# A change to a kernel

A Trainium2 kernel in raw Bass for eight cores. Each change is traced through the code before it is run; then its result is given, and at the end why.

## The inputs

From the reference program:

~~~python
kernel_name = 'mk_macaron_d2_jaxref_r8_055f7f'
~~~

The reference program's inputs, by name, type and shape, before any split over the cores:

~~~text
L0_attn_x: float32 [4, 512, 128]
L0_attn_w_qkv: float32 [128, 384]
L0_attn_w_proj: float32 [128, 128]
L0_attn_b_proj: float32 [128]
L0_ffn_g1: float32 [128]
L0_ffn_Wq: float32 [128, 128]
L0_ffn_Wdkv: float32 [128, 64]
L0_ffn_Wuk: float32 [64, 128]
L0_ffn_Wuv: float32 [64, 128]
L0_ffn_Wo: float32 [128, 128]
L0_ffn_g2: float32 [128]
L0_ffn_gate_w: float32 [128, 8]
L0_ffn_w1: float32 [8, 128, 256]
L0_ffn_w2: float32 [8, 256, 128]
L1_attn_ln1_g: float32 [4, 128]
L1_attn_ln1_b: float32 [4, 128]
L1_attn_Wq: float32 [4, 128, 256]
L1_attn_bq: float32 [4, 256]
L1_attn_Wk: float32 [4, 128, 256]
L1_attn_bk: float32 [4, 256]
L1_attn_w_g: float32 [4, 256, 1]
L1_attn_Wp: float32 [4, 256, 256]
L1_attn_bp: float32 [4, 256]
L1_attn_Wf: float32 [4, 256, 128]
L1_attn_bf: float32 [4, 128]
L1_attn_ln2_g: float32 [4, 128]
L1_attn_ln2_b: float32 [4, 128]
L1_attn_W1: float32 [4, 128, 512]
L1_attn_b1: float32 [4, 512]
L1_attn_W2: float32 [4, 512, 128]
L1_attn_b2: float32 [4, 128]
L1_ffn_Wr: float32 [8, 128]
L1_ffn_Wqkv: float32 [8, 128, 384]
L1_ffn_Wo: float32 [8, 128, 128]
~~~

## The kernel

This version passes the check below. Parts that the changes do not touch are left out, as marked.

~~~python
from contextlib import ExitStack
import numpy as np
import concourse.bass as bass
from concourse import mybir
P = 128
BATCHES = 4
CORES = 8
B = 1
N = 512
D = 128
NT = N // P
TILES = B * NT
H = 16
HD = D // H
QUADS = H // 4
# ... lines 16 to 20 left out
DEPTH = 4
ADIM = 256
HID = 512
MEXP = 8
MK = 64
ROT = 64
# ... lines 27 to 35 left out
        self.sem, self.per = sem, per
# ... lines 37 to 40 left out
        self.eng, self.sem, self.n = eng, sem, 0
# ... lines 42 to 78 left out
def keep_clock(pe, k, bank, n):
    for _ in range(n):
        pe.matmul(bank[:, :], k.blank[:, 0:P], k.blank[:, :], start=True, stop=True)
def load_table(act, k, function):
    act.activation(k.unread[:, :], k.ident[:, 0:1], function)
def open_buffers(nc, ctx, k):
    def sb(name, shape, dt=F32):
        return ctx.enter_context(nc.sbuf_tensor(name, shape, dt))
    k.x = sb("x", [P, TILES, D])
    k.y = sb("y", [P, TILES, D])
    k.ident = sb("ident", [P, P])
# ... lines 90 to 93 left out
    k.centre = sb("centre", [P, P])
    k.w_qkv_in = sb("w_qkv_in", [P, 3 * D])
    k.w_mla = sb("w_mla", [P, 3 * D])
    k.w_mla_out = sb("w_mla_out", [P, D])
    k.att_router = sb("att_router", [P, 3 * D + MEXP])
    k.w_att, k.router_raw = k.att_router[:, 0:3 * D], k.att_router[:, 3 * D:3 * D + MEXP]
    k.w_att_out = sb("w_att_out", [P, D])
# ... lines 101 to 105 left out
    k.router_rows = sb("router_rows", [MEXP, P])
    k.w_qkv = sb("mosa_w_qkv", [P, MEXP, 3 * D])
    k.w_rot = sb("mosa_w_rot", [P, MEXP, 2, ROT])
    k.w_out = sb("mosa_w_out", [P, MEXP, D])
    k.w_vT = sb("mosa_w_vT", [P, MEXP, D])
    k.rope = sb("rope", [P, NT, P])
    k.rope_rest = sb("rope_rest", [P, NT, P])
    k.rope_parts = sb("rope_parts", [P, 3, NT, P], BF16)
    k.router = sb("router", [P, MEXP])
    k.select = sb("select", [3 * R8, MEXP // 2, P], BF16)
    k.count = sb("count", [P, MEXP, MK], BF16)
# ... lines 117 to 124 stand in the diff
    k.values_ps, k.values_sb = (ctx.enter_context(nc.semaphore(n)) for n in ("value_weights_ps", "value_weights_sb"))
    k.ident_ok, k.blank_ok, k.ones_made, k.masks_made, k.masks_ok = (ctx.enter_context(nc.semaphore(n)) for n in (
        "ident_made", "blank_made", "ones_made", "masks_set", "masks_made"))
    k.router_ps, k.router_sb, k.order_made, k.rope_made = (ctx.enter_context(nc.semaphore(n)) for n in (
        "router_ps", "router_sb", "order_made", "rope_parts_made"))
    k.att_scaled, k.att_folded = (ctx.enter_context(nc.semaphore(n)) for n in ("att_weights_scaled", "att_weights_ps"))
    k.bank = [ctx.enter_context(nc.psum_tensor(f"bank{i}", [P, 512], F32)) for i in range(8)]
class Raw:
    pass
def open_raw(nc, ctx, k):
    def sb(name, shape):
        return ctx.enter_context(nc.sbuf_tensor(f"raw_{name}", shape, F32))
# ... lines 137 to 140 left out
    w.wq = sb("wq", [P, D])
    w.g1 = sb("g1", [P, 1])
def open_attention(nc, ctx, k):
    def sb(name, shape, dt=F32):
# ... lines 145 to 151 stand in the diff
    with ExitStack() as ctx:
        take = Semaphores(nc, ctx, k)
        consts = take("consts_made")
        with Part(k) as block:
            @block.sync
            def _(sp):
                sp.dma_start(w.g1[:, :], a["L0_ffn_g1"].rearrange("(p o) -> p o", o=1)).then_inc(k.mla_in, 16)
                sp.dma_start(w.wdkv[:, :], a["L0_ffn_Wdkv"]).then_inc(k.mla_in, 16)
                sp.dma_start(w.wq[:, :], a["L0_ffn_Wq"]).then_inc(k.mla_in, 16)
                leave(sp, k)
            @block.scalar
            def _(act):
                act.dma_start(k.x[:, :, :], a["L0_attn_x"].rearrange("b (t p) d -> p (b t) d", p=P)).then_inc(k.x_in, 16)
                act.dma_start(w.wukv[:, 0:D], a["L0_ffn_Wuk"]).then_inc(k.mla_in, 16)
                act.dma_start(w.wukv[:, D:2 * D], a["L0_ffn_Wuv"]).then_inc(k.mla_in, 16)
# ... lines 167 to 170 left out
            def _(pool):
                pool.memset(k.ident[:, :], 0.0).then_inc(consts, 1)
                pool.memset(k.blank[:, :], 0.0).then_inc(k.blank_ok, 1)
                pool.wait_ge(consts, 1)
                pool.affine_select(out=k.ident[:, :], in_=k.ident[:, :], compare_op=ALU.not_equal, fill=1.0,
# ... lines 176 to 182 stand in the diff
                dve.memset(k.kT[:, :, :, :], 0.0)
                dve.wait_ge(k.ident_ok, 1)
                dve.tensor_scalar(k.centre[:, :], k.ident[:, :], 1.0 / D, None, ALU.subtract)
                leave(dve, k)
# ... lines 187 to 192 left out
def make_masks(pool, k):
    pool.wait_ge(k.ident_ok, 1)
    pool.tensor_copy(k.identb[:, :], k.ident[:, :]).then_inc(k.masks_ok, 1)
    pool.memset(k.mask_wide[:, :], 0.0).then_inc(k.masks_made, 1)
    pool.wait_ge(k.masks_made, 1)
    pool.affine_select(out=k.mask_wide[:, N - P:N], in_=k.mask_wide[:, N - P:N], compare_op=ALU.is_ge, fill=NEG,
# ... lines 199 to 204 stand in the diff
        self.scaled, self.ps, self.evac, self.done = (ctx.enter_context(nc.semaphore(n)) for n in (
# ... lines 206 to 218 stand in the diff
        sp.dma_start(k.w_out[:, :, :], a["L1_ffn_Wo"].rearrange("e d j -> d e j")).then_inc(k.mosa_in, 16)
        sp.dma_start(k.rope[:, :, :], a["rope"].rearrange("(t p) j -> p t j", p=P)).then_inc(k.mosa_in, 16)
    def dve_scale(self, dve):
        w = self.k.raw
        dve.wait_ge(self.k.mla_in, 16 * 5)
        dve.tensor_scalar(w.wdkv[:, :], w.wdkv[:, :], w.g1[:, 0:1], None, ALU.mult).then_inc(self.scaled, 1)
        dve.tensor_scalar(w.wq[:, :], w.wq[:, :], w.g1[:, 0:1], HD ** -0.5, ALU.mult, ALU.mult).then_inc(self.scaled, 1)
        dve.wait_ge(self.ps, 1)
        dve.tensor_copy(w.wdkvT[:, :], self.k.bank[6][0:64, 0:P]).then_inc(self.evac, 1)
    def dve_evacuate(self, dve):
        k = self.k
        dve.wait_ge(self.ps, 2)
        dve.tensor_copy(k.w_mla[:, 0:D], k.bank[4][:, 0:D]).then_inc(self.done, 1)
        dve.wait_ge(self.ps, 3)
        dve.tensor_copy(k.w_mla[:, D:3 * D], k.bank[3][:, 0:2 * D]).then_inc(self.done, 1)
    def pe(self, pe):
# ... lines 235 to 237 left out
        pe.matmul(k.bank[6][0:64, 0:P], w.wdkv[:, :], k.centre[:, :], start=True, stop=True).then_inc(self.ps, 1)
        pe.wait_ge(self.scaled, 2)
        pe.matmul(k.bank[4][:, 0:D], k.centre[:, :], w.wq[:, :], start=True, stop=True).then_inc(self.ps, 1)
# ... lines 241 to 244 left out
        pe.wait_ge(self.done, 2)
def attention(nc, k, name, causal, fold=None, a=None):
    with ExitStack() as ctx:
        take = Semaphores(nc, ctx, k)
        def sb(n, shape, dt=F32):
            return ctx.enter_context(nc.sbuf_tensor(f"{name}_{n}", shape, dt))
        def sem(n):
            return take(f"{name}_{n}")
        def signal(n, per):
            return Signal(sem(n), per)
        w_in, w_out = (k.w_mla, k.w_mla_out) if causal else (k.w_att, k.w_att_out)
# ... lines 256 to 263 left out
        hi = sb("hi", [P, NT, 2, D], BF16)
        q_parts, k_parts, v_ones, kT = k.q_parts, k.k_parts, k.v_ones, k.kT
        qT_max = sb("qT_max", [P, QUERY_BUFS, N], BF16)
        qT = sb("qT", [P, 2, 2, N], BF16)
        rowmax = sb("rowmax", [P, H, NT])
# ... lines 269 to 275 stand in the diff
        TQ = bank[0][:, 0:256].bitcast(BF16)
        TK = bank[0][:, 256:512].bitcast(BF16)
        S1 = [bank[1], bank[2], bank[7]]
        AV = bank[3]
        S2 = [bank[4], bank[5], bank[6]]
        X = bank[0]
        XT = [bank[7], bank[0]]
# ... lines 283 to 289 stand in the diff
            rounds += [[(j, 2, 0)] for j in range(2)]
            key_order = (0, 1, 3, 2)
        else:
            at = {kt: 512 * kt for kt in range(NT)}
            rounds = [[(j, kt, 0)] for kt in range(NT) for j in range(2)]
            key_order = tuple(range(NT))
        R = len(rounds)
        PAIRS = H // 2
        def q_from(kt):
            return P * kt if causal else 0
# ... lines 300 to 312 left out
        split = [sem(f"split_{i}") for i in range(QUADS)]
        HEAD_GROUPS = tuple(slice(4 * i, 4 * i + 4) for i in range(QUADS))
        parts_placed = [sem(f"parts_placed_{i}") for i in range(QUADS)]
        first_q, first_keys = sem("first_queries_sb"), sem("first_keys_sb")
        turned_max = signal("turned_max", PAIRS)
        k_sb = signal("k_sb", PAIRS)
        max_ps = signal("max_ps", PAIRS * 2 * NT)
        max_read = signal("max_read", PAIRS * 2 * NT)
        max_part = signal("max_part", 3 * PAIRS)
        max_rows = signal("max_rows", PAIRS)
        turned_q = signal("turned_q", PAIRS)
        q_sb = signal("q_sb", PAIRS)
# ... lines 325 to 337 stand in the diff
            max_behind, q_out = 0, 1.0
            av, last_av, av_step, av_out, turn_o = 3.5, 3.0, 1.0, 3.2, 6.8
        else:
            first_score, score, turn_ahead, out_behind, out_step, turn_q = 13.2, 13.8, 9.0, 0.4, 0.5, 11.5
# ... lines 342 to 344 left out
        for p in range(PAIRS):
            first = 8 * p
            turning = max(first - turn_ahead, -2 + 4.5 * p)
# ... lines 348 to 353 left out
            if p < len(HEAD_GROUPS) - 2:
                timed.append((first + 7.2, ("place", p + 2)))
            scores = first + (score if p else first_score)
            timed += [(scores + r * 8 / R, ("score", p, r)) for r in range(R)]
            timed += [(scores + (r + 1) * 8 / R, ("select", p, r)) for r in range(R)]
        for g in range(QUADS):
            last = 8 * (2 * g + 1) + score
            ends = [last + (r + 1) * 8 / R for kt in key_order
                    for r in range(R) if (1, kt) in [c[:2] for c in rounds[r]]]
            final = g == QUADS - 1
            if final:
# ... lines 365 to 370 stand in the diff
        steps = [("x_turned",), ("qkv",)] + steps + [("end",)]
        in_x = ("x_turned", "turn_max") if causal else ("x_turned", "turn_max", "turn_q")
        in_s2 = [s for s in steps if s[0] == "score" or causal and s[0] == "turn_q"]
        place_s2 = {s: i for i, s in enumerate(in_s2)}
        def run(eng, does):
            last = None
            for s in steps:
                if s[0] in does:
                    does[s[0]](0, *s[1:], **({"x_was": last} if s[0] in in_x and does is PE_DOES else {}))
                if s[0] in in_x:
                    last = s
        PE_DOES = {}
        def wait_x_free(eng, x_was):
            if x_was is None:
                return
            kind, at = x_was[0], x_was[1:]
            if kind == "x_turned":
                eng.wait_ge(xT_sb.sem, 2)
            elif kind == "turn_max":
                if at[0] == 0:
                    eng.wait_ge(first_q, 1)
                else:
                    eng.wait_ge(k_sb.sem, k_sb(0, at[0]))
            elif kind == "turn_q":
                eng.wait_ge(q_sb.sem, at[0] + 1)
# ... lines 396 to 414 left out
        def s2_bank(*step):
            return S2[place_s2[step] % 3]
        def wait_s2_free(eng, *step):
            i = place_s2[step] - 3
            if i < 0:
                return
            was = in_s2[i]
            if was[0] == "turn_q":
# ... lines 423 to 428 stand in the diff
            @block.sync
            def _(sp):
                enter(sp, k)
                clear_used(sp, nc, k)
                if fold:
                    fold.load(sp, a)
                leave(sp, k)
            @block.gpsimd
            def _(pool):
# ... lines 438 to 447 left out
                def max_rows_step(b, p):
                    hs = slice(2 * p, 2 * p + 2)
                    def rows(i):
                        return q_parts[:, :, hs, 48 + i].rearrange("p t h -> p h t")
                    wait_apart(max_read, max_read(b, 8 * (p + 1)))
                    pool.tensor_copy(rows(0), rowmax[:, hs, :]).then_inc(max_part.sem, 1)
                    pool.wait_ge(max_part.sem, max_part(b, 3 * p + 1))
                    pool.tensor_tensor(nm_rest[:, hs, :], rowmax[:, hs, :], rows(0), ALU.subtract).then_inc(max_part.sem, 1)
                    pool.wait_ge(max_part.sem, max_part(b, 3 * p + 2))
                    pool.tensor_copy(rows(1), nm_rest[:, hs, :]).then_inc(max_part.sem, 1)
                    pool.wait_ge(max_part.sem, max_part(b, 3 * p + 3))
                    pool.tensor_tensor(rows(2), nm_rest[:, hs, :], rows(1), ALU.subtract).then_inc(max_rows.sem, 1)
                def select_step(b, p, r):
# ... lines 461 to 464 left out
                    first, last = at[kts[0]] // P, at[kts[-1]] // P
                    own = blocks[:, first:last + 1:max(last - first, 1), :]
# ... lines 467 to 469 left out
                if fold:
                    make_masks(pool, k)
                pool.wait_ge(parts_placed[0], 1)
                place(pool, 1)
# ... lines 474 to 480 stand in the diff
                    pool.wait_ge(s_scale, 3)
                    for t in range(NT):
                        pool.tensor_scalar(k.y[:, t, :], k.x[:, t, :], mv[:, t, 0:1], scale[:, 0, t:t + 1],
# ... lines 484 to 490 stand in the diff
            @block.scalar
            def _(act):
                if not fold:
                    load_table(act, k, ACT.Exp)
                enter(act, k)
                def x_turned_step(b):
                    for i in range(2):
                        act.wait_ge(xT_ps.sem, xT_ps(b, i + 1))
                        act.copy(xT[:, N // 2 * i:N // 2 * (i + 1)], XT[i][:, 0:N // 2]).then_inc(xT_sb.sem, 1)
                def qkv_step(b):
                    for t in range(NT):
# ... lines 502 to 504 left out
                        act.mul(hi[:, t, :, :].rearrange("p s d -> p (s d)"), QK[t][:, 0:2 * D],
                                scale[:, 1, t:t + 1]).then_inc(hi_sb.sem, 1)
                    if fold:
# ... lines 508 to 514 stand in the diff
                        act.wait_ge(turned_max.sem, turned_max(b, p + 1))
                        if p >= QUERY_BUFS:
                            act.wait_ge(max_ps.sem, max_ps(b, 8 * (p - QUERY_BUFS + 1)))
                        ins = act.copy(qT_max[:, p % QUERY_BUFS, :], TQ[:, :])
# ... lines 519 to 523 left out
                    if i == 1 and p >= KEY_BUFS:
                        act.wait_ge(score_ps.sem, score_ps(b, R * (p - KEY_BUFS + 1)))
# ... lines 526 to 529 left out
                def score_step(b, p, r):
                    n, g = R * p + r, p // 2
                    act.wait_ge(score_ps.sem, score_ps(b, n + 1))
                    if r == 0 and p % 2 == 0 and g >= 2:
                        act.wait_ge(av_ps.sem, av_ps(b, g - 1))
                    j, kt = rounds[r][0][:2]
                    w = sum(N - q_from(c[1]) for c in rounds[r])
                    act.activation(probs[:, g % 2, 2 * (p % 2) + j, at[kt]:at[kt] + w], s2_bank("score", p, r)[:, 0:w],
# ... lines 538 to 555 stand in the diff
            @block.vector
            def _(dve):
                def variances(i, tiles):
                    for t in tiles:
# ... lines 560 to 562 left out
                    for t in tiles:
# ... lines 564 to 568 left out
                    dve.tensor_scalar(var[:, 1, own], mv[:, own, 1], 1.0 + 1e-6 if causal else 1.0,
                                      1e-6 * eps if causal else eps, ALU.mult, ALU.add).then_inc(s_var, 1)
                enter(dve, k)
                dve.wait_ge(k.x_in, 16)
# ... lines 573 to 594 left out
                def max_step(b, p, i, j):
# ... lines 596 to 600 left out
                    if causal:
                        if n >= 4:
                            dve.wait_ge(max_read.sem, max_read(b, n - 3))
                        dve.tensor_tensor_reduce(k.masked[:, n % 4, 0:keys(t)], S1[n % 3][:, 0:keys(t)], k.mask_wide[:, N - keys(t):N],
                                                 1.0, NEG, ALU.add, ALU.max, row).then_inc(max_read.sem, 1)
                    else:
                        dve.tensor_reduce(row, S1[n % 3][:, 0:keys(t)], AX.X, ALU.max).then_inc(max_read.sem, 1)
                def turn_q_step(b, p):
                    dve.wait_ge(turned_q.sem, turned_q(b, p + 1))
# ... lines 610 to 631 stand in the diff
                        tok = (k.y if causal else k.x)[:, 2 * i:2 * i + 2, :]
                        dve.tensor_tensor(tok, END_P[i][:, 0:N // 2].rearrange("p (t d) -> p t d", t=2), tok, ALU.add)
                run(dve, {"max": max_step, "turn_q_out": turn_q_step,
                          "o_out": o_step, "end": end})
                leave(dve, k)
            @block.tensor
            def _(pe):
                enter(pe, k)
                def x_turned_step(b, x_was):
                    pe.wait_ge(k.x_in, 16)
# ... lines 642 to 674 left out
                def max_step(b, p, i, j):
# ... lines 676 to 684 left out
                    if n >= 3:
                        pe.wait_ge(max_read.sem, max_read(b, n - 2))
# ... lines 687 to 698 left out
                def score_step(b, p, r):
# ... lines 700 to 702 left out
                    wait_s2_free(pe, "score", p, r)
                    for j, kt, col in rounds[r]:
                        w = N - q_from(kt)
                        out = s2_bank("score", p, r)
                        ins = pe.matmul(out[:, col:col + w], kT[:, p % KEY_BUFS, j, P * kt:P * kt + P],
                                        qT[:, buf, p % 2, q_from(kt):N], start=True, stop=True)
                    ins.then_inc(score_ps.sem, 1)
                def av_step(b, g, kt):
# ... lines 711 to 760 stand in the diff
                run(pe, PE_DOES)
def split_in_three(eng, done, base, parts, rest, whole):
    eng.tensor_copy(parts[0], whole).then_inc(done, 1)
    eng.wait_ge(done, base + 1)
    eng.tensor_tensor(rest, whole, parts[0], ALU.subtract).then_inc(done, 1)
    eng.wait_ge(done, base + 2)
    eng.tensor_copy(parts[1], rest).then_inc(done, 1)
    eng.wait_ge(done, base + 3)
    eng.tensor_tensor(parts[2], rest, parts[1], ALU.subtract).then_inc(done, 1)
ORDER_MADE = 11
def make_order(pool, k):
# ... lines 772 to 779 left out
    for e2 in range(2):
        own = k.select[0:R8, :, MK * e2:MK * e2 + MK]
        pool.affine_select(out=own, in_=own, compare_op=ALU.not_equal, fill=1.0, base=-e2,
                           pattern=[[-2, MEXP // 2], [0, MK]], channel_multiplier=1).then_inc(made, 1)
# ... lines 784 to 810 left out
def experts(nc, k, a, name):
    with ExitStack() as ctx:
        take = Semaphores(nc, ctx, k)
        def sb(n, shape, dt=F32):
            return ctx.enter_context(nc.sbuf_tensor(f"{name}_{n}", shape, dt))
        def sem(n):
            return take(f"{name}_{n}")
# ... lines 818 to 821 left out
        HALVES, HT, HN = 2, NT // 2, N // 2
# ... lines 823 to 843 left out
        bank = k.bank
# ... lines 845 to 853 left out
        with Part(k) as block:
# ... lines 855 to 885 left out
            def _(act):
# ... lines 887 to 892 left out
                if name == "moe1":
                    act.wait_ge(k.router_ps, 1)
                    act.copy(k.router[:, :], bank[3][:, 0:MEXP]).then_inc(k.router_sb, 1)
                for i in range(HALVES):
                    act.wait_ge(s_hps, i + 1)
                    act.mul(hT[:, HN * i:HN * i + HN], T[i][:, 0:HN], g2[:, 0:1]).then_inc(s_hsb, 1)
# ... lines 899 to 909 left out
            def _(dve):
# ... lines 911 to 933 left out
                dve.tensor_tensor(away[:, :, :], logits[:, :, 0:EXPERTS],
                                  best[:, :, 0:1].to_broadcast([P, NT, EXPERTS]), ALU.subtract).then_inc(s_away, 1)
# ... lines 936 to 1037 left out
def rope_table():
    half = ROT // 2
# ... lines 1040 to 1044 left out
def mosa(nc, k, name, make_rot, out=None, stored=None):
    with ExitStack() as ctx:
        take = Semaphores(nc, ctx, k)
        def sb(n, shape, dt=F32):
            return ctx.enter_context(nc.sbuf_tensor(f"{name}_{n}", shape, dt))
        def sem(n):
            return take(f"{name}_{n}")
        E = MEXP
        PAIRS = E // 2
        ROUNDS = MK // 8
        TAKEN = -1.0
        R = R8
        GROUP = E // 2 * MK
        HALVES, HT, HN = 2, NT // 2, N // 2
# ... lines 1059 to 1093 left out
        probs = sb("probs", [P, PAIRS, MK])
# ... lines 1095 to 1098 left out
        bank = k.bank
        HT_PS, LOGIT, GATE = (bank[0], bank[1]), bank[2], bank[6]
# ... lines 1101 to 1103 left out
        TURNS, SWAPPED, RESTS, V = bank[4], bank[5], bank[6], bank[7]
# ... lines 1105 to 1125 left out
        with Part(k) as block:
# ... lines 1127 to 1139 left out
            def _(pool):
# ... lines 1141 to 1153 left out
                pool.tensor_copy(gate_part[0:R, :], gate[:, :]).then_inc(s_parts, 1)
                pool.wait_ge(s_parts, 1)
                pool.tensor_tensor(gate_rest[:, :], gate[:, :], gate_part[0:R, :], ALU.subtract).then_inc(s_parts, 1)
# ... lines 1157 to 1159 left out
                pool.tensor_tensor(gate_part[2 * R:3 * R, :], gate_rest[:, :], gate_mid[:, :], ALU.subtract).then_inc(s_parts, 1)
# ... lines 1161 to 1214 left out
            def _(dve):
                own = Chain(dve, steps)
                enter(dve, k)
                for i in range(HALVES):
                    tiles = range(HT * i, HT * i + HT)
# ... lines 1220 to 1230 left out
                def normed(t):
                    return dve.tensor_scalar(k.y[:, t, :], k.x[:, t, :], mv[:, t, 0:1], rstd[:, t:t + 1],
                                             ALU.subtract, ALU.mult)
# ... lines 1234 to 1247 left out
                for r in range(ROUNDS):
                    src = GATE[0:R, :] if r == 0 else work[:, (r - 1) % 2, :]
# ... lines 1250 to 1278 left out
                for g in range(2):
                    first, second = (slice(ROT * g + ROT // 2 * i, ROT * g + ROT // 2 * (i + 1)) for i in range(2))
# ... lines 1281 to 1320 left out
            def _(pe):
# ... lines 1322 to 1396 left out
                for e in range(E):
                    half = slice(MK * (e % 2), MK * (e % 2) + MK)
# ... lines 1399 to 1414 left out
                for e in range(E):
                    g, own = e // (E // 2), slice(MK * (e % (E // 2)), MK * (e % (E // 2)) + MK)
                    rows, half = slice(ROT * g, ROT * g + ROT), slice(MK * (e % 2), MK * (e % 2) + MK)
                    at = MK * (e % (E // 2) // 2)
# ... lines 1419 to 1430 left out
                for i in range(PAIRS):
                    for e2 in range(2):
                        rows = slice(MK * e2, MK * e2 + MK)
# ... lines 1434 to 1441 left out
                for e in range(E):
                    i, half = e // 2, slice(MK * (e % 2), MK * (e % 2) + MK)
                    h, at = i // (PAIRS // 2), D * (i % (PAIRS // 2))
# ... lines 1445 to 1476 left out
def open_additive(nc, ctx, k):
    w = k.add = Additive()
    def sb(name, shape, dt=F32):
        return ctx.enter_context(nc.sbuf_tensor(f"add_{name}", shape, dt))
# ... lines 1481 to 1494 left out
    w.rows = sb("rows", [P, DEPTH, 2 + D])
# ... lines 1496 to 1500 left out
    w.vectors_in, w.weights_in, w.mlp_in, w.scaled, w.biases, w.bpf_made = (
        ctx.enter_context(nc.semaphore(f"add_{n}")) for n in (
            "vectors_in", "weights_in", "mlp_in", "scaled", "biases_made", "bpf_made"))
    w.vecs_ps, w.bias_ps, w.wp_ps, w.sides_ps, w.wpf_ps, w.joined_ps, w.rows_ps = (
        ctx.enter_context(nc.semaphore(f"add_{n}_ps")) for n in ("vecs", "bias", "wp", "sides", "wpf", "joined", "rows"))
    w.vecs_sb, w.bias_sb, w.wpT_sb, w.sides_sb, w.wpf_sb, w.joined_sb, w.rows_sb = (
        ctx.enter_context(nc.semaphore(f"add_{n}_sb")) for n in (
            "vecs", "bias", "wpT", "sides", "wpf", "joined", "rows"))
def load_additive(sp, k, a):
    w = k.add
    for at, name in ((V_BQ, "bq"), (V_BK, "bk"), (V_WG, "w_g"), (V_BP, "bp"), (V_G1, "ln1_g"), (V_B1, "ln1_b"),
                     (V_G2, "ln2_g"), (V_B2, "ln2_b"), (V_UP, "b1")):
        src = a["L1_attn_" + name]
        src = src.rearrange("l n o -> l (n o)") if name == "w_g" else src
        src = src.rearrange("l (c p) -> (l c) p", p=P)
# ... lines 1516 to 1602 left out
        ins = pe.matmul(Bk[:, HEAD + D:JOINED], w.k_aug[:, l % 2, c, :], w.k_aug[:, l % 2, c, :],
                        start=c == 0, stop=c == C2 - 1)
# ... lines 1605 to 1615 left out
        ins = pe.matmul(F[:, 2:2 + D], w.vecs[:, col:col + 1].to_broadcast([P, P]), w.q_side[:, l, c, QF:QF + D],
                        start=c == 0, stop=c == C2 - 1)
# ... lines 1618 to 1642 left out
def fold_act_sides(act, k, E, l):
# ... lines 1644 to 1647 left out
    for s, side in enumerate((w.q_aug, w.k_aug)):
        for c in range(C2):
            n, at = (s * DEPTH + l) * C2 + c, ADIM * s + P * c
# ... lines 1651 to 1673 left out
def additive(nc, k, name="add"):
    with ExitStack() as ctx:
        take = Semaphores(nc, ctx, k)
        def sb(n, shape, dt=F32):
            return ctx.enter_context(nc.sbuf_tensor(f"{name}_{n}", shape, dt))
        def sem(n):
            return take(f"{name}_{n}")
        def signal(n, per):
            return Signal(sem(n), per)
        HALVES, HT, HN = 2, NT // 2, N // 2
# ... lines 1684 to 1726 left out
        bank = k.bank
# ... lines 1728 to 1750 left out
        def tiles(h):
# ... lines 1752 to 1756 left out
        def tail(t, part):
            at = D * (2 * (t // 2) + part)
# ... lines 1759 to 1761 left out
        with Part(k) as block:
# ... lines 1763 to 1828 left out
            def _(act):
                load_table(act, k, ACT.Gelu)
                enter(act, k)
                for i in range(DEPTH):
                    src, ahead = (x if i == 0 else z), i + 1
# ... lines 1834 to 1885 left out
            def _(dve):
# ... lines 1887 to 1913 left out
                for i in range(DEPTH):
                    src = x if i == 0 else z
# ... lines 1916 to 2012 left out
                    def normed(h):
                        dve.wait_ge(rstd_ok.sem, rstd_ok(i, h + 1))
                        for t in tiles(h):
                            ins = dve.tensor_scalar(zn2[:, t, :], zb[:, t, :], mv[:, 1, t, 0:1], rstd[:, t:t + 1],
                                                    ALU.subtract, ALU.mult)
                        ins.then_inc(zn2_ok.sem, 1)
# ... lines 2019 to 2040 left out
            def _(pe):
# ... lines 2042 to 2046 left out
                for i in range(DEPTH):
                    src, ahead = (x if i == 0 else z), i + 1
# ... lines 2049 to 2161 left out
def macaron_kernel(nc, out, **a):
    with ExitStack() as ctx:
        k = Kernel()
        stored = ctx.enter_context(nc.semaphore("stored"))
# ... lines 2166 to 2194 left out
~~~

## The check

Each version is built for the chip and then run in the instruction-level simulator with its race detector on. The run must end, and the outputs must be finite and agree with the reference within bounds. A version can fail by a data race, a semaphore race, a deadlock, NaN or inf, wrong values, a read of memory that it has not written, or a refusal by the build. The simulator fills memory that was never written with NaN and refuses most reads of bytes that still belong to an earlier tile. The race detector takes semaphore waits and drains, with what follows from them, as order. Queue order serves between TensorE's matmuls and transposes, except in the row-tile case below; on another engine it does not order a compute instruction's write after an earlier compute instruction's read, whatever the distance. It also counts as data races, when nothing orders them, two engines on one PSUM bank and 32-partition quadrant, reads included; two matmuls from different row tiles of one tiling mode into one bank and quadrant; and two Pool instructions in which different Q7 cores both read or both write the same 16 partitions, the cores being counted from each operand's start partition. A wait on an engine's compute instruction covers its earlier compute instructions. Most reads of SBUF or PSUM bytes last written under another tensor's name are refused, padding included.

## Change 1, to the kernel above

~~~diff
--- before.py
+++ after.py
@@ -117,8 +117,8 @@
     k.slot = sb("slot", [P, 1])
     k.order_mask = sb("order_mask", [P, MK])
     k.blank = sb("blank", [P, N], BF16)
-    k.x_in, k.mla_in, k.mla_out_in, k.att_in = (ctx.enter_context(nc.semaphore(n)) for n in (
-        "x_in", "mla_weights_in", "mla_out_weights_in", "att_weights_in"))
+    k.x_in, k.mla_in, k.mla_out_in, k.att_in, k.att_out_in = (ctx.enter_context(nc.semaphore(n)) for n in (
+        "x_in", "mla_weights_in", "mla_out_weights_in", "att_weights_in", "att_out_weights_in"))
     k.experts_in = ctx.enter_context(nc.semaphore("experts_weights_in"))
     k.mosa_in = ctx.enter_context(nc.semaphore("mosa_weights_in"))
     k.rot_made = ctx.enter_context(nc.semaphore("rot_weights_made"))
@@ -145,7 +145,7 @@
         return ctx.enter_context(nc.sbuf_tensor(f"attn_{name}", shape, dt))
     k.q_parts = sb("q_parts", [P, NT, H, SLOT], BF16)
     k.k_parts = sb("k_parts", [P, NT, H, SLOT], BF16)
-    k.v_ones = sb("v_ones", [P, NT, H, 32])
+    k.v_ones = sb("v_ones", [P, NT, H, 48])
     k.kT = sb("kT", [P, KEY_BUFS, 2, N], BF16)
 def setup(nc, k, a):
     w = k.raw
@@ -176,7 +176,7 @@
                                    base=0, pattern=[[-1, P]], channel_multiplier=1).then_inc(k.ident_ok, 1)
                 pool.memset(k.v_ones[:, :, :, :], 0.0).then_inc(k.ones_made, 1)
                 pool.wait_ge(k.ones_made, 1)
-                pool.memset(k.v_ones[:, :, :, HD:HD + 1], 1.0).then_inc(k.ones_made, 1)
+                pool.memset(k.v_ones[:, :, :, 16 + HD:17 + HD], 1.0).then_inc(k.ones_made, 1)
                 leave(pool, k)
             @block.vector
             def _(dve):
@@ -199,6 +199,11 @@
                        base=0, pattern=[[-1, P]], channel_multiplier=1).then_inc(k.masks_ok, 1)
     pool.memset(k.q_parts[:, :, :, 51:SLOT], 0.0).then_inc(k.masks_ok, 1)
 MASKS_OK = 3
+def joined_rows(sp, rows, weights, done):
+    for g in range(H // 4):
+        for j in range(4):
+            to, of = 64 * (g // 2) + 16 * j + 8 * (g % 2), HD * (4 * g + j)
+            sp.dma_start(rows[to:to + HD, :], weights[of:of + HD, :]).then_inc(done, 16)
 class MlaFold:
     def __init__(self, nc, ctx, k):
         self.k = k
@@ -206,13 +211,13 @@
             "mla_scaled", "mla_fold_ps", "mla_fold_evac", "mla_folded"))
     def load(self, sp, a):
         k = self.k
-        sp.dma_start(k.w_mla_out[:, :], a["L0_ffn_Wo"]).then_inc(k.mla_out_in, 16)
+        joined_rows(sp, k.w_mla_out, a["L0_ffn_Wo"], k.mla_out_in)
         sp.dma_start(k.gate_w[:, :], a["L0_ffn_gate_w"]).then_inc(k.experts_in, 16)
         sp.dma_start(k.g2[:, :], a["L0_ffn_g2"].rearrange("(p o) -> p o", o=1)).then_inc(k.experts_in, 16)
         sp.dma_start(k.w1[:, :, :], a["L0_ffn_w1"].rearrange("e d h -> d e h")).then_inc(k.experts_in, 16)
         sp.dma_start(k.w2[:, :, :, :], a["L0_ffn_w2"].rearrange("e (c p) d -> p e c d", p=P)).then_inc(k.experts_in, 16)
         sp.dma_start(k.w_qkv_in[:, :], a["L0_attn_w_qkv"]).then_inc(k.att_in, 16)
-        sp.dma_start(k.w_att_out[:, :], a["L0_attn_w_proj"]).then_inc(k.att_in, 16)
+        joined_rows(sp, k.w_att_out, a["L0_attn_w_proj"], k.att_out_in)
         sp.dma_start(k.b_att[:, :], a["L0_attn_b_proj"].partition_broadcast(P)).then_inc(k.att_in, 16)
         sp.dma_start(k.router_rows[:, :], a["L1_ffn_Wr"]).then_inc(k.mosa_in, 16)
         sp.dma_start(k.w_qkv[:, :, :], a["L1_ffn_Wqkv"].rearrange("e d j -> d e j")).then_inc(k.mosa_in, 16)
@@ -269,7 +274,7 @@
         nm_rest = sb("nm_rest", [P, H, NT])
         probs = sb("probs", [P, 2, 4, NT * N])
         oT = sb("oT", [P, 2, N])
-        rsum = sb("rsum", [P, 2, NT, 4])
+        rsum = sb("rsum", [P, 2, NT, 8])
         o = sb("o", [P, NT, D])
         oTn = sb("oTn", [P, N])
         bank = k.bank
@@ -283,7 +288,8 @@
         QK, V = bank[1:5], bank[5]
         XQ = TQ
         FIRST_TK = bank[4][:, 0:256].bitcast(BF16)
-        END_O, END_T, END_P = (bank[4], bank[5]), (bank[6], bank[0]), (bank[1], bank[2])
+        END_T, END_P = (bank[0], bank[7]), (bank[1], bank[2])
+        FINAL = QUADS - 1
         if causal:
             at = {0: 0, 1: 512, 3: 896, 2: 1024}
             rounds = [[(j, 0, 0)] for j in range(2)] + [[(j, 1, 0), (j, 3, 384)] for j in range(2)]
@@ -325,13 +331,15 @@
         score_ps = signal("score_ps", PAIRS * R)
         causal_sb = signal("probs_causal", PAIRS * R)
         probs_sb = signal("probs_sb", PAIRS * R)
-        av_ps = signal("av_ps", QUADS)
-        av_sb = signal("av_sb", QUADS)
-        turned_o = signal("turned_o", QUADS)
-        sum_inv = signal("sum_inv", QUADS)
-        o_sb = signal("o_sb", QUADS)
+        av_ps = signal("av_ps", QUADS - 1)
+        half_ps = [sem(f"av_half_ps_{i}") for i in range(2)]
+        half_sb = [sem(f"av_half_sb_{i}") for i in range(2)]
+        av_sb = signal("av_sb", 1)
+        turned_o = signal("turned_o", 3)
+        sum_inv = signal("sum_inv", 3)
+        o_sb = signal("o_sb", 3)
         oT_ps = signal("oT_ps", 1)
-        oT_sb = signal("oT_sb", 1)
+        oT_sb = [sem(f"oT_sb_{i}") for i in range(2)]
         proj_ps = signal("proj_ps", 1)
         if causal:
             first_score, score, turn_ahead, out_behind, out_step, turn_q = 12.8, 16.8, 13.8, 1.0, 0.8, 12.9
@@ -365,6 +373,7 @@
                 timed += [(e + last_av, ("av", g, kt)) for e, kt in zip(ends, key_order)]
             else:
                 timed += [(e + av + av_step * i, ("av", g, kt)) for i, (e, kt) in enumerate(zip(ends, key_order))]
+            if g == 1:
                 done = ends[-1] + 3 * av_step
                 timed += [(done + av_out, ("av_out", g)), (done + turn_o, ("o", g)), (done + turn_o + 1, ("o_out", g))]
         steps = [s for _, s in sorted(timed, key=lambda e: e[0])]
@@ -423,6 +432,8 @@
                 eng.wait_ge(q_sb.sem, q_sb(0, was[1] + 1))
             else:
                 eng.wait_ge(probs_sb.sem, probs_sb(0, R * was[1] + was[2] + 1))
+        def end_bank(i):
+            return s2_bank("score", PAIRS - 1, R - 3 + i)
         def turned_queries(p):
             return s2_bank("turn_q", p)[:, 0:256].bitcast(BF16) if causal else XQ
         with Part(k) as block:
@@ -474,7 +485,7 @@
                 run(pool, {"max_rows": max_rows_step, "place": lambda b, i: place(pool, i),
                            **({"select": select_step} if causal else {})})
                 if fold:
-                    pool.wait_ge(k.att_in, 16 * 3)
+                    pool.wait_ge(k.att_in, 16 * 2)
                     pool.tensor_scalar(k.w_qkv_in[:, 0:D], k.w_qkv_in[:, 0:D], HD ** -0.5, None, ALU.mult).then_inc(k.att_scaled, 1)
                 if causal:
                     pool.tensor_tensor(scale[:, 0, :], var[:, 0, :], half2[:, 0, :], ALU.pow).then_inc(s_scale, 1)
@@ -484,7 +495,7 @@
                                            ALU.subtract, ALU.mult).then_inc(base_made, 1)
                 else:
                     pool.wait_ge(xT_sb.sem, 2)
-                    pool.wait_ge(k.att_in, 16 * 3)
+                    pool.wait_ge(k.att_in, 16 * 2)
                     for t in range(NT):
                         pool.tensor_tensor(k.x[:, t, :], k.x[:, t, :], k.b_att[:, :], ALU.add).then_inc(base_made, 1)
                 leave(pool, k)
@@ -508,7 +519,7 @@
                         act.wait_ge(k.ones_made, 2)
                     act.wait_ge(v_ps.sem, 1)
                     for t in range(NT):
-                        act.mul(v_ones[:, t, :, 0:HD], V[:, P * t:P * t + P].rearrange("p (h e) -> p h e", e=HD),
+                        act.mul(v_ones[:, t, :, 16:16 + HD], V[:, P * t:P * t + P].rearrange("p (h e) -> p h e", e=HD),
                                 scale[:, 1, t:t + 1]).then_inc(v_sb.sem, 1)
                 def turn_max_out(b, p, i):
                     if i == 0:
@@ -538,18 +549,15 @@
                                    ACT.Exp).then_inc(probs_sb.sem, 1)
                 def av_out(b, g):
                     act.wait_ge(av_ps.sem, av_ps(b, g + 1))
-                    act.copy(oT[:, g % 2, :], AV[:, :]).then_inc(av_sb.sem, 1)
+                    act.copy(oT[:, 0, :], AV[:, :]).then_inc(av_sb.sem, 1)
                 def end(b):
-                    for i in range(2):
-                        half = slice(N // 2 * i, N // 2 * (i + 1))
-                        act.wait_ge(av_ps.sem, av_ps(b, QUADS))
-                        act.copy(oT[:, 1, half], AV[:, half]).then_inc(av_sb.sem, 1)
-                    for i in range(2):
-                        act.wait_ge(oT_ps.sem, i + 1)
-                        act.copy(oTn[:, N // 2 * i:N // 2 * (i + 1)], END_T[i][:, 0:N // 2]).then_inc(oT_sb.sem, 1)
+                    act.wait_ge(half_ps[1], 1)
+                    act.copy(oT[:, 1, N // 2:N], AV[:, N // 2:N]).then_inc(half_sb[1], 1)
+                    act.wait_ge(oT_ps.sem, 2)
+                    act.copy(oTn[:, N // 2:N], END_T[1][:, 0:N // 2]).then_inc(oT_sb[1], 1)
                     if fold:
                         act.wait_ge(k.att_folded, 1)
-                        act.copy(k.att_router[:, :], bank[7][:, 0:3 * D + MEXP])
+                        act.copy(k.att_router[:, :], end_bank(2)[:, 0:3 * D + MEXP])
                 run(act, {"x_turned": x_turned_step, "qkv": qkv_step, "turn_max_out": turn_max_out, "score": score_step,
                           "av_out": av_out, "end": end})
                 leave(act, k)
@@ -610,22 +618,27 @@
                     if p >= 4:
                         dve.wait_ge(score_ps.sem, score_ps(b, R * (p - 3)))
                     dve.tensor_copy(qT[:, (p // 2) % 2, p % 2, :], turned_queries(p)[:, :]).then_inc(q_sb.sem, 1)
-                def normed(g, i, src, tiles):
-                    Xo = src.rearrange("p (t j e) -> p t j e", t=tiles.stop - tiles.start, j=4)
-                    sums = rsum[:, g % 2, tiles, :]
+                def normed(n, two, src, tiles):
+                    Xo = src.rearrange("p (t h e) -> p t h e", t=tiles.stop - tiles.start, h=8)
+                    sums = rsum[:, two, tiles, :]
                     dve.reciprocal(sums, Xo[:, :, :, HD]).then_inc(sum_inv.sem, 1)
-                    dve.wait_ge(sum_inv.sem, sum_inv(0, g + i + 1))
-                    oo = o[:, tiles, :].rearrange("p t (g j e) -> p t g j e", g=QUADS, j=4)
-                    dve.tensor_tensor(oo[:, :, g, :, :], Xo[:, :, :, 0:HD],
-                                      sums.unsqueeze(3).to_broadcast([P, tiles.stop - tiles.start, 4, HD]),
+                    dve.wait_ge(sum_inv.sem, sum_inv(0, n + 1))
+                    oo = o[:, tiles, 64 * two:64 * two + 64].rearrange("p t (h e) -> p t h e", e=HD)
+                    dve.tensor_tensor(oo, Xo[:, :, :, 0:HD],
+                                      sums.unsqueeze(3).to_broadcast([P, tiles.stop - tiles.start, 8, HD]),
                                       ALU.mult).then_inc(o_sb.sem, 1)
                 def o_step(b, g):
-                    dve.wait_ge(turned_o.sem, turned_o(b, g + 1))
-                    normed(g, 0, AV[:, :], slice(0, NT))
+                    dve.wait_ge(turned_o.sem, 1)
+                    normed(0, 0, AV[:, :], slice(0, NT))
                 def end(b):
-                    for i in range(2):
-                        dve.wait_ge(turned_o.sem, turned_o(b, QUADS + i))
-                        normed(QUADS - 1, i, END_O[i][:, 0:N // 2], slice(2 * i, 2 * i + 2))
+                    dve.wait_ge(half_ps[0], 1)
+                    dve.tensor_copy(oT[:, 1, 0:N // 2], AV[:, 0:N // 2]).then_inc(half_sb[0], 1)
+                    dve.wait_ge(turned_o.sem, 2)
+                    normed(1, 1, end_bank(0)[:, 0:N // 2], slice(0, 2))
+                    dve.wait_ge(oT_ps.sem, 1)
+                    dve.tensor_copy(oTn[:, 0:N // 2], END_T[0][:, 0:N // 2]).then_inc(oT_sb[0], 1)
+                    dve.wait_ge(turned_o.sem, 3)
+                    normed(2, 1, end_bank(1)[:, 0:N // 2], slice(2, 4))
                     dve.wait_ge(base_made, NT)
                     for i in range(2):
                         dve.wait_ge(proj_ps.sem, i + 1)
@@ -711,50 +724,75 @@
                     done = max(r for r in range(R) if kt in [c[1] for c in rounds[r]])
                     ready = causal_sb if causal else probs_sb
                     pe.wait_ge(ready.sem, ready(b, R * (2 * g + 1) + done + 1))
-                    if kt == key_order[0] and g:
-                        pe.wait_ge(o_sb.sem, o_sb(b, g))
-                    for j in range(4):
-                        w = N - q_from(kt)
-                        ins = pe.matmul(AV[32 * j:32 * j + 32, q_from(kt):N], v_ones[:, kt, 4 * g + j, :],
-                                        probs[:, g % 2, j, at[kt]:at[kt] + w], start=kt == key_order[0],
-                                        stop=kt == key_order[-1])
-                    if kt == key_order[-1]:
-                        ins.then_inc(av_ps.sem, 1)
+                    if kt == key_order[0] and g == 2:
+                        pe.wait_ge(o_sb.sem, 1)
+                    if causal and g == FINAL and kt == key_order[-1]:
+                        half_turned(0)
+                    def product(lo, hi):
+                        for j in range(4):
+                            ins = pe.matmul(AV[32 * j:32 * j + 32, lo:hi],
+                                            v_ones[:, kt, 4 * g + j, 16 * (1 - g % 2):16 * (1 - g % 2) + 32],
+                                            probs[:, g % 2, j, at[kt] + lo - q_from(kt):at[kt] + hi - q_from(kt)],
+                                            start=g % 2 == 0 and kt == key_order[0], stop=g % 2 == 1 and kt == key_order[-1])
+                        return ins
+                    if g < FINAL:
+                        ins = product(q_from(kt), N)
+                        if kt == key_order[-1]:
+                            ins.then_inc(av_ps.sem, 1)
+                    elif causal:
+                        ins = product(q_from(kt), N)
+                        if kt == 1:
+                            ins.then_inc(half_ps[0], 1)
+                        elif kt == key_order[-1]:
+                            ins.then_inc(half_ps[1], 1)
+                    elif kt < key_order[-1]:
+                        product(0, N)
+                    else:
+                        for i in range(2):
+                            product(N // 2 * i, N // 2 * i + N // 2).then_inc(half_ps[i], 1)
+                def half_turned(i):
+                    pe.wait_ge(half_sb[i], 1)
+                    for t in range(2):
+                        u = 2 * i + t
+                        ins = pe.transpose(end_bank(i)[:, P * t:P * t + P], oT[:, 1, P * u:P * u + P], k.ident[:, :])
+                    ins.then_inc(turned_o.sem, 1)
+                def half_joined(i):
+                    pe.wait_ge(o_sb.sem, 2 + i)
+                    for t in range(2):
+                        ins = pe.transpose(END_T[i][:, P * t:P * t + P], o[:, 2 * i + t, :], k.ident[:, :])
+                    ins.then_inc(oT_ps.sem, 1)
+                def half_out(i):
+                    pe.wait_ge(oT_sb[i], 1)
+                    for t in range(2):
+                        u = 2 * i + t
+                        ins = pe.matmul(END_P[i][:, P * t:P * t + P], oTn[:, P * u:P * u + P], w_out[:, :],
+                                        start=True, stop=True)
+                    ins.then_inc(proj_ps.sem, 1)
                 def o_step(b, g):
-                    pe.wait_ge(av_sb.sem, av_sb(b, g + 1))
+                    pe.wait_ge(av_sb.sem, 1)
                     for t in range(NT):
-                        ins = pe.transpose(AV[:, P * t:P * t + P], oT[:, g % 2, P * t:P * t + P], k.ident[:, :])
+                        ins = pe.transpose(AV[:, P * t:P * t + P], oT[:, 0, P * t:P * t + P], k.ident[:, :])
                     ins.then_inc(turned_o.sem, 1)
                 def end(b):
-                    pe.wait_ge(k.mla_out_in if causal else k.att_in, 16 * (1 if causal else 3))
-                    for i in range(2):
-                        pe.wait_ge(av_sb.sem, av_sb(b, QUADS + i))
-                        for t in range(2):
-                            u = 2 * i + t
-                            ins = pe.transpose(END_O[i][:, P * t:P * t + P], oT[:, 1, P * u:P * u + P], k.ident[:, :])
-                        ins.then_inc(turned_o.sem, 1)
+                    pe.wait_ge(k.mla_out_in if causal else k.att_out_in, 16 * H)
+                    pe.wait_ge(max_read.sem, max_read(b, 8 * PAIRS))
+                    if not causal:
+                        half_turned(0)
+                    half_joined(0)
+                    half_turned(1)
                     if fold:
                         pe.wait_ge(k.att_scaled, 1)
-                        pe.matmul(bank[7][:, 0:3 * D], k.centre[:, :], k.w_qkv_in[:, :], start=True, stop=True)
+                        pe.matmul(end_bank(2)[:, 0:3 * D], k.centre[:, :], k.w_qkv_in[:, :], start=True, stop=True)
                         pe.wait_ge(k.mosa_in, 64)
-                        pe.transpose(bank[7][:, 3 * D:3 * D + MEXP], k.router_rows[:, :],
+                        pe.transpose(end_bank(2)[:, 3 * D:3 * D + MEXP], k.router_rows[:, :],
                                      k.ident[0:MEXP, 0:MEXP]).then_inc(k.att_folded, 1)
-                    else:
-                        keep_clock(pe, k, bank[7], 2)
-                    for i in range(2):
-                        pe.wait_ge(o_sb.sem, o_sb(b, QUADS + i))
-                        for t in range(2):
-                            ins = pe.transpose(END_T[i][:, P * t:P * t + P], o[:, 2 * i + t, :], k.ident[:, :])
-                        ins.then_inc(oT_ps.sem, 1)
-                    for i in range(2):
-                        pe.wait_ge(oT_sb.sem, i + 1)
-                        for t in range(2):
-                            u = 2 * i + t
-                            ins = pe.matmul(END_P[i][:, P * t:P * t + P], oTn[:, P * u:P * u + P], w_out[:, :],
-                                            start=True, stop=True)
-                        ins.then_inc(proj_ps.sem, 1)
+                    half_out(0)
+                    if not fold:
+                        keep_clock(pe, k, AV, 1)
+                    half_joined(1)
+                    half_out(1)
                     leave(pe, k)
-                    keep_clock(pe, k, bank[6], 4)
+                    keep_clock(pe, k, AV, 4)
                 PE_DOES.update({"x_turned": x_turned_step, "qkv": qkv_step, "turn_max": turn_max_step, "max": max_step,
                                 "turn_q": turn_q_step, "score": score_step, "av": av_step, "o": o_step,
                                 "end": end})
~~~

### Trace

**Step 1. The diff, hunk by hunk.**
- `open_buffers`: new semaphore `k.att_out_in`.
- `v_ones`: last dimension 32 becomes 48, fp32.
- `setup`: the ones column moves from `HD` to `16 + HD` (24).
- `joined_rows`: sixteen 8-row DMAs into a permuted weight, each adding 16.
- `MlaFold.load`: `w_mla_out` and `w_att_out` use it, on `mla_out_in` and `att_out_in`.
- `rsum`: last dimension 4 becomes 8.
- Banks: `END_O` is gone, `END_T` is banks 0 and 7, `FINAL` is 3.
- Signals: `av_ps` per 3, new `half_ps[2]` and `half_sb[2]`, `oT_sb` a pair, others resized.
- Schedule: `av_out`, `o`, `o_out` only for g == 1.
- `end_bank(i)`: the S2 bank of score (7, R-3+i).
- Pool: `att_in` waits drop from 48 to 32.
- ACT: value write at 16:24, `oT` slot 0 for the middle copy, and a new `end` for half 1.
- DVE: `normed` handles eight heads; `end` copies half 0 of `AV`.
- PE: `av_step` accumulates two quads and signals halves; `end` is reordered.

**Step 2. Does the packed layout give the right heads?** For even g the weight slice is 16:48: values fall on output rows 32j+0..7 and the ones on 32j+8. For odd g the slice is 0:32: values fall on 32j+16..23 and the ones on 32j+24. After the transpose, groups of 16 columns are indexed h = 2j + g%2, and `Xo[:, :, :, HD]` reads each group's sum. Column `64*two + 8*h` equals 64(g//2)+16j+8(g%2), which is `to` in `joined_rows`, with source row 8(4g+j). For g=3, j=3: to = 64+48+8 = 120, of = 120; for g=1, j=0: to = 8, of = 32. The mapping holds.

**Step 3. Are the extra columns initialised?** `pool.memset(k.v_ones[:, :, :, :], 0.0)` covers all 48 columns. The ones go to 24 and ACT fills 16:24 after `k.ones_made` 2 (the fold branch). Columns 0:16 and 25:48 stay zero, so each quad adds zero to the other's rows. No NaN comes from here.

**Step 4. Accumulation.** `start` is true only for g%2 == 0 and kt == 0. That first product is 512 columns wide, on each of four separate quadrants. Later products and the odd quad add. Before g == 2 restarts the bank, `pe.wait_ge(o_sb.sem, 1)` waits for the DVE's last read of the transposed `AV`. The order is covered.

**Step 5. Semaphore totals.** `att_in` now receives `w_qkv_in` and `b_att`: 32, as waited. `mla_out_in` and `att_out_in` each receive 16 × 16 = 256 and are waited at `16 * H` = 256, the full total, so no partial count is mistaken for one DMA. `av_ps` reaches 3; ACT waits g-1 = 1 and 2 before reusing `probs`, and `av_out` waits 2. `sum_inv`, `turned_o` and `o_sb` each reach 3.

**Step 6. Middle `o` step in the causal case.** The last end for g=1 is 24+16.8+8 = 48.8, so `o` is at 48.8+3+6.8 = 58.6. The first av of g=2 is at 40+16.8+2.67+3.5 = 62.97. PE issues `o` before it waits on `o_sb`, so there is no cycle. The non-causal constants after `turn_q=11.5` are left out.

**Step 7. Final quad, causal, by hand.** `key_order` is (0, 1, 3, 2). `ends` has equal values for kt 1 and kt 3, because one round holds both: `[(j, 1, 0), (j, 3, 384)]`. The stable sort keeps kt 1 before kt 3. PE issues:
- kt 0: columns 0:512.
- kt 1: columns 128:512, last matmul increments `half_ps[0]`.
- kt 3: columns 384:512, into `AV`, all four quadrants.
- kt 2: first `half_turned(0)`, which waits `half_sb[0]`, then columns 256:512.

Columns 0:256 are indeed final after kt 1, so the values are complete. Is the bank free of PE while DVE reads it? DVE does
`dve.wait_ge(half_ps[0], 1)` then `dve.tensor_copy(oT[:, 1, 0:N // 2], AV[:, 0:N // 2])`.
That wait covers PE through kt 1 only. The kt 3 matmuls wait for `ready` of the round kt 1 already used, so nothing holds them. The wait on `half_sb[0]` stands only in front of kt 2.

**Step 8. Does anything else order kt 3 with that copy?** `AV = bank[3]` is one bank; the copy reads all 128 partitions, hence all four quadrants. PE attaches no increment to kt 3, and in its `end` DVE waits on nothing but `half_ps[0]` before the copy. Disjoint columns do not help: the Trainium skill's PSUM page says two engines on the same bank and quadrant collide whatever the address, reads included. The pair is unordered and also likely to overlap in time.

**Step 9. The non-causal attention.** At kt 3 the loop runs `product(0, 256).then_inc(half_ps[0], 1)` and immediately `product(256, 512).then_inc(half_ps[1], 1)`. DVE's copy of `AV[:, 0:256]` may start after the first increment, while four matmuls write columns 256:512 of the same bank. No wait separates them. In addition ACT copies `AV[:, N // 2:N]` after `half_ps[1]`, and neither that copy nor the DVE copy waits for the other, so ACT and DVE may read bank 3 together. This is the same fault twice more.

**Step 10. Remaining `end` banks.** In the causal case R = 6, and `half_turned(0)` follows the wait for the last `causal_sb` round, so the score bank it overwrites should have been read; how `causal_sb` is incremented is left out. `END_T` and `END_P` reuse S1 banks after `max_read(b, 8 * PAIRS)`. `keep_clock` on `AV` comes after `half_turned(1)` waited for ACT's copy, and `half_turned(0)` for DVE's. These close.

**Step 11. Deadlock or refusal.** `half_turned(0)` inside av kt 2 waits for DVE's `end`, whose earlier steps rest on PE steps scheduled before it; no cycle is visible. `v_ones` grows by 4·16·16·4 = 4096 bytes per partition; the total cannot be formed. Operands are SBUF for matmul inputs and fp32 PSUM outputs at partitions 0/32/64/96, all legal. A read before `stop` is allowed by the PSUM page.

**Step 12. Weighing.** Layout, counts and weight permutation agree. The fault met first is in the causal attention: DVE reads bank 3 after `half_ps[0]` while PE's kt 3 product writes the same bank and quadrants with no order. It stands on every schedule as an unordered pair. The forecast is a data race by PSUM bank conflict.

Verdict before the run: it fails with a data race (chance of passing: 6 in 100).

### Result

The version failed with a data race.

~~~text
PsumBankConflict: PSUM bank conflict (core 0): DVE READ(bank3) and the earlier PE WRITE(bank3) both use PSUM bank 3, partitions 0-31, and nothing orders them: the earlier instruction is PE instruction #324 and engine DVE is only synchronized with PE instructions through #323.
Prior Instruction I-1313 :  PE Matmult wait:S[mla1_probs_causal]>=46 out=[dt.float32@bank3_set+384:[[512, 32], [1, 128]]] in=[dt.float32@mla1_probs_set+9088:[[16384, 128], [1, 128]], dt.float32@attn_v_ones_set+2880:[[3072, 128], [1, 32]]] start_tensor_calc=False stop_tensor_calc=False tile_size=(128, 32) tile_position=(0, 0) 
Current Instruction I-796 : DVE TensorCopy wait:S[mla1_av_half_ps_0]>=1 out=[dt.float32@mla1_oT_set+512:[[1024, 128], [1, 256]]] in=[dt.float32@bank3_set:[[512, 128], [1, 256]]]  update:S[mla1_av_half_sb_0]++1
~~~

## Trying a fix

Step 7 found this: DVE's copy waits for `half_ps[0]` (PE through #323, kt 1), while #324, the kt 3 product at column 384 that waited for `probs_causal` 46, writes bank 3. Step 9's non-causal pairs need the same cure.

~~~diff
--- before.py
+++ after.py
@@ -742,5 +742,5 @@
                     elif causal:
                         ins = product(q_from(kt), N)
-                        if kt == 1:
+                        if kt == key_order[-2]:
                             ins.then_inc(half_ps[0], 1)
                         elif kt == key_order[-1]:
@@ -750,4 +750,6 @@
                     else:
                         for i in range(2):
+                            if i == 1:
+                                pe.wait_ge(half_sb[0], 1)
                             product(N // 2 * i, N // 2 * i + N // 2).then_inc(half_ps[i], 1)
                 def half_turned(i):
~~~

Causal `half_ps[0]` now follows kt 3, and kt 2 already waits for `half_sb[0]`. The non-causal second half gains that wait. ACT's copy follows `half_ps[1]`, hence DVE's copy too. Each semaphore still rises once. DVE's copy needs only the first half, so no cycle is visible. The remaining risk is a fault hidden behind this one, in the end banks, the permuted weights or the left-out schedule constants. Chance of passing: 84 in 100.

The patched version stopped with an error in the simulator.

~~~text
RuntimeError: Attempt to read from psum tensor bank3 but that data is in the middle of an accumulation group. 
~~~

### A second try, on top of the first

The first fault is gone, and a second one that it hid now shows; the first patch left it in place. The simulator refuses a read of `bank3` inside an accumulation group. The message names no instruction. Counting from the code, the final causal quad runs kt 0, 1, 3, 2, and `stop` is true only at kt 2. DVE's copy follows kt 3, and kt 2 waits for that copy, so the group is always open then. The change's early `half_ps[0]` set this off. The middle quads' full read after kt 2 suggests that the closing product ends the bank's group. The non-causal halves slip similarly: the second adds after the first's `stop`. This repair puts both copies behind one closing product and keeps DVE and ACT apart; `half_sb[0]` does that.

~~~diff
--- before.py
+++ after.py
@@ -333,5 +333,5 @@
         probs_sb = signal("probs_sb", PAIRS * R)
         av_ps = signal("av_ps", QUADS - 1)
-        half_ps = [sem(f"av_half_ps_{i}") for i in range(2)]
+        half_ps = [sem("av_half_ps_0")]
         half_sb = [sem(f"av_half_sb_{i}") for i in range(2)]
         av_sb = signal("av_sb", 1)
@@ -552,5 +552,5 @@
                     act.copy(oT[:, 0, :], AV[:, :]).then_inc(av_sb.sem, 1)
                 def end(b):
-                    act.wait_ge(half_ps[1], 1)
+                    act.wait_ge(half_sb[0], 1)
                     act.copy(oT[:, 1, N // 2:N], AV[:, N // 2:N]).then_inc(half_sb[1], 1)
                     act.wait_ge(oT_ps.sem, 2)
@@ -727,6 +727,4 @@
                     if kt == key_order[0] and g == 2:
                         pe.wait_ge(o_sb.sem, 1)
-                    if causal and g == FINAL and kt == key_order[-1]:
-                        half_turned(0)
                     def product(lo, hi):
                         for j in range(4):
@@ -736,21 +734,7 @@
                                             start=g % 2 == 0 and kt == key_order[0], stop=g % 2 == 1 and kt == key_order[-1])
                         return ins
-                    if g < FINAL:
-                        ins = product(q_from(kt), N)
-                        if kt == key_order[-1]:
-                            ins.then_inc(av_ps.sem, 1)
-                    elif causal:
-                        ins = product(q_from(kt), N)
-                        if kt == key_order[-2]:
-                            ins.then_inc(half_ps[0], 1)
-                        elif kt == key_order[-1]:
-                            ins.then_inc(half_ps[1], 1)
-                    elif kt < key_order[-1]:
-                        product(0, N)
-                    else:
-                        for i in range(2):
-                            if i == 1:
-                                pe.wait_ge(half_sb[0], 1)
-                            product(N // 2 * i, N // 2 * i + N // 2).then_inc(half_ps[i], 1)
+                    ins = product(q_from(kt), N)
+                    if kt == key_order[-1]:
+                        ins.then_inc(av_ps.sem if g < FINAL else half_ps[0], 1)
                 def half_turned(i):
                     pe.wait_ge(half_sb[i], 1)
@@ -779,6 +763,5 @@
                     pe.wait_ge(k.mla_out_in if causal else k.att_out_in, 16 * H)
                     pe.wait_ge(max_read.sem, max_read(b, 8 * PAIRS))
-                    if not causal:
-                        half_turned(0)
+                    half_turned(0)
                     half_joined(0)
                     half_turned(1)
~~~

Every read of `AV` now follows the product with `stop` true. DVE copies half 0 after `half_ps[0]`, and ACT copies half 1 after `half_sb[0]`, so PE, DVE and ACT take bank 3 in turn. PE waits for the copies only in `end`, after its last product, so no cycle is visible. The packed quads and the split tail remain. Hidden faults in the end banks or the left-out lines are the remaining risk. Chance of passing: 86 in 100.

The patched version passed the check.

The pass confirms that no race or open-group read remains; it was not run on a chip. The patch cures the race: PE, DVE and ACT take bank 3 in turn. It gives up copying and turning the first half ahead of the last causal product, and copying both halves at once. On "The non-causal halves slip similarly": the second product adds after a `stop`, and no run reported it. No further place to mend shows.

## Why change 1 failed

The rule that decides the race comes from the Trainium skill's PSUM page, and the checker enforces it: two engines on one bank and quadrant need an order, even at disjoint columns and even when both read.

The second rule is the simulator's: data of an open accumulation group may not be read. It is stricter than the chip, where that page allows a synchronised read of a partial sum and gives the last-matmul flag no observable effect. So finished values in columns 0:256 were not enough. The group must be closed before the copy. For later products to run beside the copy, the part read early needs a group of its own, in a bank or quadrants that they leave alone.

On a chip an overlap raises `PSUM_COLLISION` and can return wrong data; not run. The earlier kernel waited for the whole last quad, its closing product included, through `av_ps` before any copy, and ACT made both copies.

The trace in hindsight. Steps 7 and 8 decided the race, and the first message confirms the pair.

Step 11 is false as a forecast for this check in "A read before `stop` is allowed by the PSUM page": that holds for the hardware, but the simulator refused such a read once the race was gone.

Step 10 is false in "`END_T` and `END_P` reuse S1 banks": S1 is banks 1, 2 and 7, while `END_T[0]` is bank 0, which holds `TQ`, `TK` and `X`. The `max_read` wait counts no read of bank 0.

Step 9's non-causal conflicts, PE against DVE and ACT against DVE on bank 3, follow from the printed code but were not reported. The patched version has neither: one closing product precedes both copies, and ACT waits for `half_sb[0]`.

Step 10 left how `causal_sb` is incremented open, and step 6 left non-causal constants open. The runs show neither.

To carry over. When a completion signal is moved earlier so that another engine can read part of a PSUM bank, check every access by another engine to that bank and quadrant that comes after the signal, reads included and whatever its columns, for an order with that read, and check that the accumulation group is closed by then, which the simulator asks even where the values are final.
